# A change to a kernel

A Trainium2 kernel in raw Bass. Each change is traced through the code before it is run; then its result is given, and at the end why.

## The inputs

From the reference program:

~~~python
kernel_name = 'mk_prb_d2_jaxref_r8_58c9eb'
~~~

The reference program's inputs, by name, type and shape:

~~~text
L0_attn_hidden_states: float32 [2, 1024, 128]
L0_attn_q_w: float32 [768, 128]
L0_attn_k_w: float32 [768, 128]
L0_attn_v_w: float32 [192, 128]
L0_attn_a_w: float32 [6, 128]
L0_attn_b_w: float32 [6, 128]
L0_attn_g_w: float32 [192, 128]
L0_attn_o_w: float32 [128, 192]
L0_attn_conv_q_w: float32 [768, 4]
L0_attn_conv_k_w: float32 [768, 4]
L0_attn_conv_v_w: float32 [192, 4]
L0_attn_A_log: float32 [6]
L0_attn_dt_bias: float32 [6]
L0_attn_norm_weight: float32 [192]
L0_ffn_Wqkv: float32 [6, 128, 3072]
L0_ffn_q_scale: float32 [6, 64]
L0_ffn_k_scale: float32 [6, 64]
L0_ffn_Wo: float32 [6, 1024, 128]
L0_ffn_ln_g: float32 [6, 128]
L0_ffn_ln_b: float32 [6, 128]
L0_ffn_W1: float32 [6, 128, 682]
L0_ffn_b1: float32 [6, 682]
L0_ffn_W2: float32 [6, 341, 128]
L0_ffn_b2: float32 [6, 128]
L1_attn_Wq: float32 [128, 128]
L1_attn_bq: float32 [128]
L1_attn_Wk: float32 [128, 128]
L1_attn_bk: float32 [128]
L1_attn_Wv: float32 [128, 128]
L1_attn_bv: float32 [128]
L1_attn_Wo: float32 [128, 128]
L1_attn_bo: float32 [128]
L1_ffn_col_emb: float32 [16, 128]
L1_ffn_gate_w1: float32 [128, 64]
L1_ffn_gate_b1: float32 [64]
L1_ffn_gate_w2: float32 [64, 16]
L1_ffn_gate_b2: float32 [16]
L1_ffn_W_cols: float32 [16, 128, 32]
L1_ffn_b_cols: float32 [16, 32]
L1_ffn_proj_w: float32 [512, 128]
L1_ffn_proj_b: float32 [128]
L1_ffn_ln_g: float32 [128]
L1_ffn_ln_b: float32 [128]
~~~

## The kernel

This version passes the check below. Parts that the changes do not touch are left out, as marked.

~~~python
from contextlib import ExitStack
from dataclasses import dataclass
import numpy as np
import concourse.bass as bass
from concourse import mybir
F32 = mybir.dt.float32
BF16 = mybir.dt.bfloat16
I32 = mybir.dt.int32
ALU = mybir.AluOpType
ACT = mybir.ActivationFunctionType
AX = mybir.AxisListType.X
P = 128
BATCH, SEQ, D = 2, 1024, 128
NT = BATCH * SEQ // P
TB = SEQ // P
NEG = -1e30
EXP_MAX = 87.0
def buffers(nc, ctx):
    taken = []
    def sb(name, shape, dt=F32):
        return ctx.enter_context(nc.sbuf_tensor(name, shape, dt))
    def ps(name, shape, dt=F32):
        return ctx.enter_context(nc.psum_tensor(name, shape, dt))
    def sem(name):
        taken.append(nc.alloc_semaphore(name))
        return taken[-1]
# ... lines 27 to 45 left out
        last = eng.tensor_tensor(y, tmp, y, ALU.mult)
# ... lines 47 to 49 left out
def normalise(nc, x, xn, xnT, ident, tag, begin_loads):
    GT = 4
    with ExitStack() as ctx:
        sb, ps, sem = buffers(nc, ctx)
# ... lines 54 to 91 left out
def gated_delta(nc, x, xn, ident, identb, dram, load_inputs):
    with ExitStack() as ctx:
        sb, ps, sem = buffers(nc, ctx)
# ... lines 95 to 98 left out
        logdecay = sb("logdecay", [P, NT, GH])
        decay = sb("decay", [P, 3, NT, GH])
        rinv = sb("rinv", [P, 2 * GH, NT])
        cleared = sem("cleared")
        with ExitStack() as first:
# ... lines 104 to 110 left out
            tri = wsb("d_tri", [P, 3, P])
# ... lines 112 to 117 left out
            with nc.Block() as block:
# ... lines 119 to 122 left out
                def _(pool):
                    pool.memset(xnT[:, :, 0:KCONV - 1], 0.0)
                    pool.memset(vT[:], 0.0).then_inc(cleared, 1)
                    pool.wait_ge(cleared, 1)
# ... lines 127 to 132 left out
GH, HK, HV, KCONV = 6, 128, 32, 4
# ... lines 134 to 136 left out
LEVELS = 7
FIRST, LAST = 4, LEVELS - 1
BLK = 1 << FIRST
# ... lines 140 to 143 left out
AMT = 4
def delta_inputs(nc, ident, xnT, qT, kT, vT, gate, beta, rinv, decay, weights):
    beta, logdecay = beta
    with ExitStack() as ctx:
        sb, ps, sem = buffers(nc, ctx)
        w_qkv, w_abg, w_conv, dt_bias, a_log, tri, w_ld = weights
# ... lines 150 to 164 left out
        sums = norms[1]
        init = sem("d_init")
# ... lines 167 to 185 left out
        def rows(f):
# ... lines 187 to 195 left out
        def _(pe):
            pe.wait_ge(w_ld, 96)
            pe.wait_ge(init, 1)
            with pe.Fori(0, BATCH) as b:
                for f in range(NBLK):
# ... lines 201 to 209 left out
                    if f >= 2:
# ... lines 211 to 215 left out
                        for c in range(SEQ // 512):
                            mm = pe.matmul(norms[c][0:2 * GH, :], unit[:, 2 * GH - 1 - head:4 * GH - 1 - head],
                                           sqd[f % 2][:, 512 * c:512 * c + 512], start=(head == 0), stop=(head == 2 * GH - 1),
                                           skip_group_check=True)
# ... lines 220 to 238 left out
        def _(act):
            act.wait_ge(init, 1)
            act.wait_ge(w_ld, 96)
            with act.Fori(0, BATCH) as b:
# ... lines 243 to 265 left out
                for c in range(2):
                    last = act.activation(ssqT[:, bass.ds(b, 1), 512 * c:512 * c + 512].rearrange("p a t -> p (a t)"),
                                          norms[c][0:2 * GH, :], ACT.Copy)
                last.then_inc(norm_rdy, 1)
            for t in range(NT):
                act.wait_ge(z_done, t + 1)
                act.activation(gate[:, t, :], zp[t % 2][:, 2 * GH:2 * GH + VD], ACT.Silu)
                act.activation(zab[:, t, :], zp[t % 2][:, 0:2 * GH], ACT.Copy).then_inc(z_rdy, 1)
            act.wait_ge(z_rdy, NT)
            act.wait_ge(gate_step, 1)
            act.activation(beta[:], beta[:], ACT.Exp, scale=-1.0).then_inc(act_step, 1)
            act.activation(a_log[:], a_log[:], ACT.Exp).then_inc(act_step, 1)
            act.wait_ge(gate_step, 3)
            act.activation(e1[:], s1[:], ACT.Exp, scale=-1.0).then_inc(act_step, 1)
            act.wait_ge(sums_done, 1)
            act.activation(decay[:].rearrange("p a t h -> p (a t h)"), sums[:, 0:3 * SMALL], ACT.Exp).then_inc(act_step, 1)
            act.wait_ge(act_step, 4)
        @block.vector
        def _(dve):
            dve.memset(unit[:], 0.0).then_inc(unit_rdy, 1)
            dve.wait_ge(unit_rdy, 1)
            dve.memset(unit[:, 2 * GH - 1:2 * GH], 1.0).then_inc(init, 1)
# ... lines 288 to 292 left out
            with dve.Fori(0, BATCH) as b:
                for f in range(NBLK):
                    i = b * NBLK + f
                    m = rows(f)
# ... lines 297 to 314 left out
            def over(row):
                return row[:].rearrange("p (o h) -> p o h", o=1).to_broadcast([P, NT, GH])
            dve.wait_ge(z_rdy, NT)
            step(dve.tensor_scalar(beta[:], zab[:, :, GH:2 * GH], -EXP_MAX, None, ALU.max))
            step(dve.tensor_tensor(za[:], zab[:, :, 0:GH], over(dt_bias), ALU.add))
# ... lines 320 to 330 left out
            step(dve.scalar_tensor_tensor(pl[:], pl[:], 2.0, za[:], ALU.mult, ALU.add))
            step(dve.scalar_tensor_tensor(logdecay[:], pl[:], -1.0, over(a_log), ALU.mult, ALU.mult))
            assert steps == GATE_G - 1
            step(dve.tensor_scalar(logdecay[:], logdecay[:], NEG, None, ALU.max))
            step(dve.tensor_scalar(beta[:], beta[:], 1.0, None, ALU.add))
            step(dve.reciprocal(beta[:], beta[:]))
        @block.gpsimd
        def _(pool):
            pool.wait_ge(ssq_rdy, 1)
            flat = rinv[:].rearrange("p f t -> p (f t)")
            rsqrt(pool, flat, ssq[:], rs_tmp[:], 0.0, 1e-6, rinv_step, 0, tick["pool"])
            pool.wait_ge(rinv_step, RSQRT_STEPS)
            pool.tensor_scalar(rinv[:, 0:GH, :], rinv[:, 0:GH, :], float(HK) ** -0.5, None, ALU.mult).then_inc(rinv_rdy, 1)
            pool.wait_ge(rinv_rdy, 1)
def delta_chunks(nc, spare, ident, identb, kqT, vT, gate, beta, logdecay, rinv, decay, dram):
    with ExitStack() as ctx:
# ... lines 347 to 353 stand in the diff
        minus = sb("c_minus", [P, NT, GH])
# ... lines 355 to 370 stand in the diff
        kn = carved(0, GH, P)
        bv = [carved(GH * P + VD * i, GH, HV) for i in range(2)]
        out = [carved(GH * P + VD * (2 + i), GH, HV) for i in range(2)]
# ... lines 374 to 394 stand in the diff
        def place(m):
            return m % BATCH, m % BATCH * TB + m // BATCH
        def tokens(m):
            b, t = place(m)
# ... lines 399 to 423 stand in the diff
            return bass.AP(tensor=matrix.tensor, offset=0, ap=[[BLK * (P + 1), PROBS], [P, BLK], [1, BLK]])
# ... lines 425 to 441 stand in the diff
                    sp.wait_ge(bm_ld, 16 * (m - 1))
                sp.dma_start(rows_of(lower_out[m % 2]), amt[m % AMT][:, :, 0, :]).then_inc(ao_done, 16)
                sp.wait_ge(ao_done, 16 * (m + 1))
                if m >= 2:
                    sp.wait_ge(bx_rdy, m - 1)
                sp.dma_start(bm[m % 2][:], diagonal_of(lower_out[m % 2])).then_inc(bm_ld, 16)
# ... lines 448 to 460 stand in the diff
                    blocks_in(m + 1)
                inverses_back(m)
        @block.tensor
        def _(pe):
            def turn_values(m):
                if has(m - 2):
                    pe.wait_ge(kn_rdy, 2 * (m - 2) + 1)
                else:
                    pe.wait_ge(gt_rdy, 2 * (m + 2) + 1)
                for c, (c0, cn) in enumerate(VB):
                    mm = pe.transpose(g_ps[1][:, c0:c0 + cn], vT[0:cn, c, tokens(m)], ident[0:cn, 0:cn])
                mm.then_inc(v_done, 1)
            def turn_keys(m, a):
                if has(m + 4):
                    pe.wait_ge(gt_rdy, 2 * (m + 4) + a + 1)
                elif has(m + 3):
                    pe.wait_ge(amt_rdy, PAIRS * (m + 3) + a + 2)
                elif a == 0 and has(m + 1):
                    pe.wait_ge(bv_rdy, m + 2)
                else:
                    pe.wait_ge(kn_rdy, 2 * m - 1 + a)
                for k in range(HALF):
                    mm = pe.transpose(heads(g_ps[1 - a])[:, k, :], kqT[:, 0, HALF * a + k, tokens(m)], ident[:])
                mm.then_inc(kT_done, 1)
            def decays(m, a):
                pe.wait_ge(m1_rdy, m + 1)
                if m >= 1:
                    pe.wait_ge(amt_rdy, PAIRS * (m - 1) + a + 2)
                bank = heads(g_ps[1 - a])
                pe.matmul(bank, identb[:], causal[:].rearrange("p (o t) -> p o t", o=1).to_broadcast([P, HALF, P]),
                          start=True, stop=False, skip_group_check=True)
                pe.matmul(bank, tri[:, 1, :], m1[:, half(a), :], start=False, stop=True, skip_group_check=True)\
                  .then_inc(gam_done, 1)
            def products(m, p):
                if p == 0:
                    pe.wait_ge(gt_rdy, 2 * m + 2)
                    if m >= 4:
                        pe.wait_ge(kn_rdy, 2 * (m - 4) + 2)
                elif p == 1 and m >= 2:
                    pe.wait_ge(bv_rdy, m - 1)
                elif p == 2:
                    pe.wait_ge(amt_rdy, PAIRS * m + 1)
                for k in range(2):
                    h = 2 * p + k
# ... lines 505 to 547 stand in the diff
                if p == 0 and m >= 1:
                    pe.wait_ge(s_rdy, m)
                    pe.wait_ge(o_rdy, m)
                for h in (2 * p, 2 * p + 1):
                    for a in range(2):
                        mm = pe.matmul(s_ps[:, VD * a + HV * h:VD * a + HV * h + HV], kqT[:, a, h, tokens(m)], state[b][:, h, :],
                                       start=True, stop=True, skip_group_check=True)
# ... lines 555 to 561 stand in the diff
                mm.then_inc(x_done, 1)
            def to_state(m, p):
                pe.wait_ge(x_rdy, m + 1)
                pe.wait_ge(kn_rdy, 2 * m + 2)
                for h in (2 * p, 2 * p + 1):
                    pe.matmul(s_ps[:, VD + HV * h:VD + HV * h + HV], kn[:, h, :], xd[:, h, :], start=True, stop=True, skip_group_check=True)
                    mm = pe.matmul(s_ps[:, HV * h:HV * h + HV], amt[m % AMT][:, h, 1, :], xs[:, h, :], start=True, stop=True,
                                   skip_group_check=True)
                mm.then_inc(od_done, 1)
# ... lines 571 to 629 stand in the diff
                    act.wait_ge(od_done, PAIRS * m)
                act.activation(kn[:, half(a), :], heads(g_ps[1 - a]), ACT.Copy).then_inc(kn_rdy, 1)
            def decay_factors(m, a):
                act.wait_ge(gam_done, 2 * m + a + 1)
# ... lines 634 to 657 stand in the diff
                t = place(m)[1]
                po = s_ps[:, 0:2 * VD].rearrange("p (a h v) -> p a h v", a=2, h=GH)
                dve.wait_ge(po_done, PAIRS * m + PAIRS)
                if m >= 2:
                    dve.wait_ge(out_rdy, m - 1)
                dve.tensor_tensor(out[m % 2], po[:, 1], per_head(decay[:, 0], m, HV), ALU.mult)
                if m >= 1:
                    dve.wait_ge(x_done, 2 * m)
                dve.wait_ge(bv_rdy, m + 1)
                for h in range(GH):
                    last = dve.scalar_tensor_tensor(rhs[:, h, :], po[:, 0, h, :], minus[:, t, h:h + 1], bv[m % 2][:, h, :], ALU.mult, ALU.add)
                last.then_inc(r_rdy, 1)
            def solution(m):
                x = heads(s_ps, HV, GH)
                dve.wait_ge(x_done, 2 * m + 2)
                if m >= 1:
                    dve.wait_ge(od_done, PAIRS * m)
                dve.tensor_copy(xs, x)
                dve.tensor_tensor(xd[:], x, per_head(fade, m, HV), ALU.mult).then_inc(x_rdy, 1)
            def advance(m):
                b = place(m)[0]
                dve.wait_ge(od_done, PAIRS * m + PAIRS)
                dve.wait_ge(s_dec, m + 1)
                dve.wait_ge(r_rdy, m + 1)
                dve.tensor_tensor(state[b][:], heads(s_ps, HV, GH, VD), state[b][:], ALU.add).then_inc(s_rdy, 1)
                dve.tensor_tensor(out[m % 2], heads(s_ps, HV, GH), out[m % 2], ALU.add).then_inc(o_rdy, 1)
            def take_values(m):
                dve.wait_ge(v_done, m + 1)
                if m >= 2:
                    dve.wait_ge(r_rdy, m - 1)
                dve.tensor_tensor(bv[m % 2], heads(g_ps[1], HV, GH), per_head(unnorm, m, HV), ALU.mult).then_inc(bv_rdy, 1)
            def weigh(m, p):
                dve.wait_ge(kq_done, PAIRS * m + p + 1)
# ... lines 691 to 699 stand in the diff
                    both = gt[:, h:h + 1, :].to_broadcast([P, 2, P])
# ... lines 701 to 721 stand in the diff
            dve.tensor_tensor(gain[:], gain[:], r_k, ALU.mult).then_inc(small_rdy, 1)
# ... lines 723 to 767 stand in the diff
            def block_inverse(m, lo, hi):
                mine = bx[m % 2]
                def step(ins, k):
                    ins.then_inc(bx_step, 1)
                    pool.wait_ge(bx_step, (2 * BLK - 1) * m + k)
                if lo == 0:
# ... lines 774 to 780 stand in the diff
                    factor = bm[m % 2][:, j, j + 1:BLK].rearrange("p (i o) -> p i o", o=1).to_broadcast([PROBS, n, w])
                    step(pool.tensor_tensor(bt[:, 0:n, 0:w], factor, mine[:, j:j + 1, 0:w].to_broadcast([PROBS, n, w]), ALU.mult), 2 * j + 2)
                    last = pool.tensor_tensor(mine[:, j + 1:BLK, 0:w], mine[:, j + 1:BLK, 0:w], bt[:, 0:n, 0:w], ALU.subtract)
                    step(last, 2 * j + 3)
                if hi == BLK - 1:
                    pool.sem_inc(bx_rdy, 1)
            def fade_state(m):
                b = place(m)[0]
                pool.wait_ge(po_done, PAIRS * m + PAIRS)
                if m >= 2:
                    pool.wait_ge(s_rdy, m - 1)
                pool.tensor_tensor(state[b][:], state[b][:], per_head(decay[:, 2], m, HV), ALU.mult).then_inc(s_dec, 1)
            def gated(m):
                t = place(m)[1]
                tile = gate[:, t, :].rearrange("p (h v) -> p h v", h=GH)
                pool.wait_ge(o_rdy, m + 1)
                pool.tensor_tensor(tile, out[m % 2], tile, ALU.mult).then_inc(out_rdy, 1)
            r_q = rinv[:, 0:GH, :].rearrange("p h (t o) -> p t h o", o=1).to_broadcast([P, NT, GH, HV])
            gates = gate[:].rearrange("p t (h v) -> p t h v", h=GH)
            pool.tensor_tensor(gates, gates, r_q, ALU.mult).then_inc(scaled, 1)
            pool.wait_ge(small_rdy, 4)
            pool.wait_ge(scaled, 1)
            for s in range(-3, UNITS + 1):
                if has(s - 1):
                    fade_state(s - 1)
                if has(s + 2):
                    block_inverse(s + 2, 0, BLK - 1)
                if has(s - 1):
                    gated(s - 1)
def delta_outputs(nc, x, ident, og, dram):
    PAIR, QUAD = 2, 4
    with ExitStack() as ctx:
        sb, ps, sem = buffers(nc, ctx)
# ... lines 814 to 820 left out
        tp = [ps(f"o_tp{i}", [P, PAIR, len(VB), P]) for i in range(3)]
        yp = [ps(f"o_yp{i}", [P, QUAD, D]) for i in range(NT // QUAD)]
        x_ld, w_ld, wo_rdy, ms_rdy, rs_rdy, tp_done, oT_rdy, y_done, x_rdy, tick = (sem("o_" + s) for s in (
            "x_ld", "w_ld", "wo_rdy", "ms_rdy", "rs_rdy", "tp_done", "oT_rdy", "y_done", "x_rdy", "tick"))
        block = ctx.enter_context(nc.Block())
        @block.sync
        def _(sp):
            sp.dma_start(wo[:], dram["d_wo"]).then_inc(w_ld, 16)
            for c, (c0, cn) in enumerate(VB):
                sp.dma_start(nw[0:cn, c:c + 1], dram["d_nw"][:, c0:c0 + cn].rearrange("o d -> d o")).then_inc(w_ld, 16)
            sp.dma_start(x[:], dram["x"].rearrange("(t p) d -> p t d", p=P)).then_inc(x_ld, 16)
        @block.vector
        def _(dve):
# ... lines 834 to 840 left out
            for t in range(NT):
                dve.wait_ge(y_done, QUAD * (t // QUAD) + QUAD)
                dve.scalar_tensor_tensor(x[:, t, :], yp[t // QUAD][:, t % QUAD, :], rstd[:, t:t + 1], x[:, t, :], ALU.mult, ALU.add)\
                   .then_inc(x_rdy, 1)
            dve.wait_ge(x_rdy, NT)
# ... lines 846 to 885 left out
def delta_constants():
    r, t = np.arange(P)[:, None], np.arange(P)[None, :]
    tri = np.stack([r <= t, r > t, np.ones((P, P), bool)], 1).astype(np.float32)
    causal = np.where(t < r, np.float32(NEG), np.float32(0))
    blocks = np.stack([(r // (2 * n) == t // (2 * n)) & (t % (2 * n) >= n) & (r % (2 * n) < n)
# ... lines 891 to 901 left out
DEPTH, HEADS, DH, WIN = 6, 16, 64, 32
# ... lines 903 to 916 left out
GT = 4
# ... lines 918 to 927 left out
def local_layers(nc, x, h0, ident, identb, dram):
    with ExitStack() as ctx:
        sb, ps, sem = buffers(nc, ctx)
# ... lines 931 to 967 left out
        const_ld = sem("l_const_ld")
        w_ld = [sem(f"l_w_ld{i}") for i in range(2)]
        tab_ld = [sem(f"l_tab_ld{i}") for i in range(2)]
        init = sem("l_init")
# ... lines 972 to 978 left out
        v_done, v_rdy, vw_rdy = (sem("l_" + s) for s in ("v_done", "v_rdy", "vw_rdy"))
        pT_done, pT_rdy, pv_done, oS_rdy, oT_done, oT_rdy, y_done, h_rdy = (sem("l_" + s) for s in (
            "pT_done", "pT_rdy", "pv_done", "oS_rdy", "oT_done", "oT_rdy", "y_done", "h_rdy"))
        x_done, x_rdy, st_rdy, mv_rdy, var_rdy, xn_rdy, xnT_done, xnT_rdy = (sem("l_" + s) for s in (
            "x_done", "x_rdy", "st_rdy", "mv_rdy", "var_rdy", "xn_rdy", "xnT_done", "xnT_rdy"))
        g_done, gl_rdy, a_done, u_rdy, f_done, f_rdy, edge_rdy, side_rdy = (sem("l_" + s) for s in (
# ... lines 985 to 998 left out
        def has(m):
            return 0 <= m < TILES
        @block.sync
        def _(sp):
            def weights(layer, part):
                c0, c1 = WPARTS[part]
                sp.dma_start(wts[layer % 2][:, c0:c1], dram["l_wts"][layer, :, c0:c1]).then_inc(w_ld[layer % 2], 16)
            def tables(layer):
                sp.dma_start(tab[layer % 2][:], dram["l_tables"]).then_inc(tab_ld[layer % 2], 16)
# ... lines 1008 to 1044 left out
        def _(pe):
# ... lines 1046 to 1102 left out
            def values(m):
# ... lines 1104 to 1118 left out
                for pair in range(HP):
                    for wd in range(NWIN):
                        for e in range(2):
# ... lines 1122 to 1126 left out
                            last = pe.matmul(O[e][WIN * wd:WIN * wd + WIN, DH * pair:DH * pair + DH],
                                             pT[r, pair, WIN * wd:WIN * wd + WIN], keys, start=True, stop=True,
                                             skip_group_check=True)
# ... lines 1130 to 1374 left out
        def _(dve):
# ... lines 1376 to 1405 left out
            def sums(m):
                dve.wait_ge(e_rdy, m + 1)
                dve.tensor_reduce(rs[m % 2][:].rearrange("p (e a) -> p e a", e=2), pn[m % 2][:].rearrange("p a e k -> p e a k"), AX,
                                  ALU.add).then_inc(rs_sum, 1)
                dve.wait_ge(rs_sum, m + 1)
                dve.reciprocal(rs[m % 2][:], rs[m % 2][:]).then_inc(rs_rdy, 1)
# ... lines 1412 to 1474 left out
            def result(k):
                g = k % 4
                part = x[:, GT * g:GT * g + GT, :].rearrange("p a d -> p (a d)")
# ... lines 1478 to 1526 left out
        def _(pool):
# ... lines 1528 to 1530 left out
            def scale(m):
# ... lines 1532 to 1606 left out
def local_layer_constants():
    half = np.arange(0, DH, 2, dtype=np.float32)
# ... lines 1609 to 1613 left out
    scale = np.concatenate([base[None, :] ** power[:, None]] * 2, -1).astype(np.float32)
# ... lines 1615 to 1621 left out
    mask = np.where(out | first, np.float32(NEG), np.float32(0))
# ... lines 1623 to 1638 left out
AH, AD = 16, D // 16
SPAN = 3 * P
QUADS, GROUP = 4, 4
VW, VS = 32, 16
RING = 3
def windowed_attention(nc, x, xn, xnT, ident, dram, load_mixture):
    with ExitStack() as ctx:
        sb, ps, sem = buffers(nc, ctx)
# ... lines 1647 to 1651 left out
        mask = sb("a_mask", [P, SPAN])
# ... lines 1653 to 1659 left out
        inv = sb("a_inv", [P, AH])
        on = sb("a_on", [P, D])
# ... lines 1662 to 1670 left out
        AHEAD, BANKS = 2, 3
# ... lines 1672 to 1678 left out
        t_ps = [ps(f"a_t{i}", [P, 512]) for i in range(BANKS)]
# ... lines 1680 to 1683 left out
        def has(t):
            return 0 <= t < NT
# ... lines 1686 to 1697 left out
        def _(pe):
# ... lines 1699 to 1729 left out
            def values(t, quads):
# ... lines 1731 to 1734 left out
                for j in quads:
                    for a in range(lo, hi + 1):
                        for g in range(GROUP):
                            h = GROUP * j + g
                            q0 = P * (1 - a)
                            mm = pe.matmul(o_ps[VW * g:VW * g + VW, P * j:P * j + P], v[:, t + a, VS * h:VS * h + VW],
                                           pT[(t + a) % RING][:, h, q0:q0 + P], start=(a == lo), stop=(a == hi),
                                           skip_group_check=True)
# ... lines 1743 to 1763 left out
            for c in range(NC):
                if c >= 2:
                    pe.wait_ge(v_rdy, c - 1)
                for k in range(4):
                    t = 4 * c + k
                    mm = pe.matmul(t_ps[c % 2][:, P * k:P * k + P], xnT[:, P * t:P * t + P], w[:, 2 * QUADS, :], start=True, stop=True,
                                   skip_group_check=True)
# ... lines 1771 to 1805 left out
        def _(act):
            act.wait_ge(bq_rdy, 1)
            for c in range(NC):
                for j in range(QUADS):
                    act.wait_ge(proj_done, 2 * (c * QUADS + j) + 1)
                    act.activation(qT[:, j, 512 * c:512 * c + 512], proj_ps[2 * (j % 2)][:], ACT.Identity, bias=bias_q[:, j:j + 1],
                                   scale=float(AD) ** -0.5).then_inc(q_rdy, 1)
# ... lines 1813 to 1836 left out
        def _(dve):
# ... lines 1838 to 1852 left out
            def divide(t):
                heads = m_ps[:].rearrange("q (h e) -> q h e", h=AH)
# ... lines 1855 to 1892 left out
        def _(pool):
# ... lines 1894 to 1896 left out
            def clear(t, j):
                lo, hi = near(t)
                heads = slice(GROUP * j, GROUP * j + GROUP)
                pool.wait_ge(p_rdy, AH * t + GROUP * j + GROUP)
                if lo == -1:
                    part = pT[t % RING][:, heads, 0:P]
                    last = pool.affine_select(out=part, in_=part, pattern=[[0, GROUP], [1, P]], compare_op=ALU.is_ge, fill=0.0,
                                              base=0, channel_multiplier=-1)
                if hi == 1:
                    part = pT[t % RING][:, heads, 2 * P:3 * P]
# ... lines 1907 to 1921 left out
def attention_constants():
    i, j = np.arange(P)[:, None], np.arange(P)[None, :]
    mask = np.stack([j < i, np.zeros((P, P), bool), j > i], 1)
# ... lines 1925 to 1942 left out
def mixture_weights(nc, ctx, dram):
    sb, ps, sem = buffers(nc, ctx)
# ... lines 1945 to 1949 left out
    rows = sb("m_rows", [P, 3, D])
# ... lines 1951 to 1961 left out
def column_mixture(nc, x, xn, xnT, ident, dram, mixture):
    with ExitStack() as ctx:
        sb, ps, sem = buffers(nc, ctx)
        w, pw, gw1, gw2, bcol = mixture.w, mixture.pw, mixture.gw1, mixture.gw2, mixture.bcol
        rows, emb, spread, order, loaded = mixture.rows, mixture.emb, mixture.spread, mixture.order, mixture.loaded
# ... lines 1967 to 1998 left out
        def over(small, n):
            return small.rearrange("p (t o) -> p t o", o=1).to_broadcast([P, small.shape[1], n])
# ... lines 2001 to 2015 left out
            def columns(g):
                for c in range(CB):
                    project(NG + g * CB + c, w[:, P * c:P * c + P], P, g)
# ... lines 2019 to 2212 left out
        sb, ps, sem = buffers(nc, ctx)
        x = sb("x", [P, NT, D])
        xn = sb("xn", [P, NT, D])
        ident = sb("ident", [P, P])
# ... lines 2217 to 2244 left out
    tri, causal, blocks = delta_constants()
# ... lines 2246 to 2264 left out
    dram = {k: nc.dram_tensor("in_" + k, a.shape, mybir.dt.from_np(a.dtype), kind="ExternalInput").ap() for k, a in arrays.items()}
# ... lines 2266 to 2269 left out
~~~

## The check

Each version is built for the chip and then run in the instruction-level simulator with its race detector on. The run must end, and the outputs must be finite and agree with the reference within bounds. A version can fail by a data race, a semaphore race, a deadlock, NaN or inf, wrong values, a read of memory that it has not written, or a refusal by the build. The simulator fills memory that was never written with NaN and refuses most reads of bytes that still belong to an earlier tile.

## Change 1, to the kernel above

~~~diff
--- before.py
+++ after.py
@@ -347,7 +347,8 @@
         sb, ps, sem = buffers(nc, ctx)
         tri = sb("c_tri", [P, 3, P])
         causal = sb("c_causal", [P, P], BF16)
-        blocks = sb("c_blocks", [P, LAST - FIRST, P], BF16)
+        blocks = sb("c_blocks", [P, P], BF16)
+        second = sb("c_second", [P, 2])
         gain = sb("c_gain", [P, NT, GH])
         fade = sb("c_fade", [P, NT, GH])
         unnorm = sb("c_unnorm", [P, NT, GH])
@@ -355,16 +356,19 @@
         m1 = sb("c_m1", [P, GH, P])
         gt = sb("c_gt", [P, GH, P])
         amt = [sb(f"c_amt{i}", [P, GH, 2, P]) for i in range(AMT)]
-        atm = [sb(f"c_atm{i}", [P, GH, P]) for i in range(LAST - FIRST)]
-        inv = [sb(f"c_inv{i}", [P, GH, P]) for i in range(2)]
+        inv16 = [sb(f"c_inv16_{i}", [P, GH, BLK]) for i in range(2)]
+        ic = [sb(f"c_ic{i}", [P, GH, 2 * BLK]) for i in range(2)]
+        icT = [sb(f"c_icT{i}", [P, GH, 2 * BLK]) for i in range(2)]
+        u4 = sb("c_u4", [P, GH, 2 * BLK])
+        u5 = sb("c_u5", [P, GH, 2 * BLK])
+        u6 = sb("c_u6", [P, GH, P // 2])
+        upper = sb("c_upper", [P // 2, GH, P // 2])
         invT = [sb(f"c_invT{i}", [P, GH, P]) for i in range(2)]
-        u = sb("c_u", [P, GH, P // 2])
         eye = sb("c_eye", [PROBS, BLK, BLK])
         bm = [sb(f"c_bm{i}", [PROBS, BLK, BLK]) for i in range(2)]
         bx = [sb(f"c_bx{i}", [PROBS, BLK, BLK]) for i in range(2)]
         bt = sb("c_bt", [PROBS, BLK, BLK])
         lower_out = [nc.dram_tensor(f"c_lower_out{i}", (GH, P + 1, P), F32).ap() for i in range(2)]
-        first_in = [nc.dram_tensor(f"c_first_in{i}", (GH, P + 1, P), F32).ap() for i in range(2)]
         state = [sb(f"c_state{i}", [P, GH, HV]) for i in range(BATCH)]
         def carved(at, n, width):
             return spare[:, at:at + n * width].rearrange("p (h v) -> p h v", h=n)
@@ -374,21 +378,22 @@
         rhs = carved(GH * P + VD * 4, GH, HV)
         xs = carved(GH * P + VD * 5, GH, HV)
         xd = sb("c_xd", [P, GH, HV])
-        level_ps = [ps(f"c_level{a}", [P, 512]) for a in range(2)]
-        t_ps = [ps(f"c_tps{a}", [P, 512]) for a in range(2)]
+        low_ps = ps("c_low", [P, 512])
+        left_ps = ps("c_left", [P, 512])
         g_ps = [ps(f"c_gps{i}", [P, 512]) for i in range(2)]
         s_ps = ps("c_sps", [P, 512])
-        (const_ld, small_rdy, scaled, init, cleared, m1_rdy, v_done, bv_rdy, gam_done, gt_rdy, kq_done, amt_rdy, atm_rdy,
-         ao_done, bm_ld, bx_step, bx_rdy, xo_done, inv_ld,
-         u_done, u_rdy, w_done, t_rdy, ttf_rdy, tt_done, tt_rdy, kT_done, kn_rdy, po_done, r_rdy, x_done, x_rdy,
+        (const_ld, small_rdy, scaled, init, m1_rdy, v_done, bv_rdy, gam_done, gt_rdy, kq_done, amt_rdy,
+         ao_done, bm_ld, bx_step, bx_rdy, inv_ld, ic_step, ic_rdy,
+         u_done, u_rdy, w_done, t_rdy, up_rdy, tt_rdy, ttf_rdy, kT_done, kn_rdy, po_done, r_rdy, x_done, x_rdy,
          od_done, s_dec, s_rdy, o_rdy, out_rdy) = (sem("c_" + s) for s in (
-            "const_ld small_rdy scaled init cleared m1_rdy v_done bv_rdy gam_done gt_rdy kq_done amt_rdy atm_rdy "
-            "ao_done bm_ld bx_step bx_rdy xo_done inv_ld "
-            "u_done u_rdy w_done t_rdy ttf_rdy tt_done tt_rdy kT_done kn_rdy po_done r_rdy x_done x_rdy "
+            "const_ld small_rdy scaled init m1_rdy v_done bv_rdy gam_done gt_rdy kq_done amt_rdy "
+            "ao_done bm_ld bx_step bx_rdy inv_ld ic_step ic_rdy "
+            "u_done u_rdy w_done t_rdy up_rdy tt_rdy ttf_rdy kT_done kn_rdy po_done r_rdy x_done x_rdy "
             "od_done s_dec s_rdy o_rdy out_rdy").split())
         UNITS = BATCH * TB
         HALF = GH // 2
         PAIRS = GH // 2
+        TILE = 2 * BLK
         block = ctx.enter_context(nc.Block())
         def has(m):
             return 0 <= m < UNITS
@@ -399,25 +404,10 @@
             return slice(P * t, P * t + P)
         def half(a):
             return slice(HALF * a, HALF * a + HALF)
+        def strip(g):
+            return slice(TILE * g, TILE * g + TILE)
         def heads(bank, n=P, k=HALF, at=0):
             return bank[:, at:at + k * n].rearrange("p (h t) -> p h t", h=k)
-        def pieces(a):
-            return heads(level_ps[a], P // 2)
-        def corrections(a):
-            return heads(level_ps[a], P // 2, HALF, HALF * P // 2)
-        def columns(x, l, odd):
-            lead = " ".join("abc"[:len(x.shape) - 1])
-            x = x.rearrange(f"{lead} (n e s) -> {lead} n e s", e=2, s=1 << l)
-            return x[..., odd, :]
-        def blocked(x, l):
-            lead = " ".join("abc"[:len(x.shape) - 1])
-            return x.rearrange(f"{lead} (n s) -> {lead} n s", s=1 << l)
-        def at_level(m, l, a):
-            return 2 * (LAST - FIRST + 1) * m + 2 * (l - FIRST) + a + 1
-        def at_turn(m, l, a):
-            return 2 * (LAST - FIRST + 1) * m + 2 * (l - FIRST + 1) + a + 1
-        def at_change(m, l, a):
-            return 2 * (LAST - FIRST) * m + 2 * (l - FIRST) + a + 1
         def rows_of(matrix):
             return bass.AP(tensor=matrix.tensor, offset=0, ap=[[P, P], [(P + 1) * P, GH], [1, P]])
         def diagonal_of(matrix):
@@ -425,17 +415,16 @@
         def per_head(small, m, n):
             t = place(m)[1]
             return small[:, t:t + 1, :].rearrange("p o h -> p h o").to_broadcast([P, GH, n])
+        u4_ps, w4_ps, w4T_ps = heads(low_ps, BLK, GH), heads(left_ps, BLK, GH), heads(left_ps, BLK, GH, GH * BLK)
+        u5_ps, w5_ps, w5T_ps = heads(low_ps, TILE, GH), heads(left_ps, TILE, GH), heads(left_ps, TILE, GH, GH * TILE)
+        u6_ps, w6_ps = heads(low_ps, P // 2, GH), heads(left_ps, P // 2, GH)
         @block.sync
         def _(sp):
             sp.dma_start(tri[:], dram["d_tri"]).then_inc(const_ld, 16)
             sp.dma_start(causal[:], dram["d_causal"]).then_inc(const_ld, 16)
-            sp.dma_start(blocks[:], dram["d_blocks"][:, FIRST:LAST, :]).then_inc(const_ld, 16)
+            sp.dma_start(blocks[:], dram["d_blocks"][:, FIRST, :]).then_inc(const_ld, 16)
             sp.dma_start(eye[:], dram["ident"][0:BLK, 0:BLK].rearrange("(o i) c -> o i c", o=1).broadcast_to([PROBS, BLK, BLK]))\
               .then_inc(const_ld, 16)
-            sp.wait_ge(cleared, 1)
-            for i in range(2):
-                sp.dma_start(rows_of(first_in[i]), inv[0][:]).then_inc(xo_done, 16)
-            sp.wait_ge(xo_done, 32)
             def blocks_in(m):
                 sp.wait_ge(amt_rdy, PAIRS * m + PAIRS)
                 if m >= 2:
@@ -448,13 +437,9 @@
             def inverses_back(m):
                 sp.wait_ge(bx_rdy, m + 1)
                 if m >= 2:
-                    sp.wait_ge(inv_ld, 16 * (m - 1))
-                sp.dma_start(diagonal_of(first_in[m % 2]), bx[m % 2][:]).then_inc(xo_done, 16)
-                sp.wait_ge(xo_done, 32 + 16 * (m + 1))
-                if m >= 2:
-                    sp.wait_ge(u_done, at_level(m - 2, LAST, 1))
-                    sp.wait_ge(tt_done, at_turn(m - 2, LAST - 1, 1))
-                sp.dma_start(inv[m % 2][:], rows_of(first_in[m % 2])).then_inc(inv_ld, 16)
+                    sp.wait_ge(ic_rdy, m - 1)
+                for h in range(GH):
+                    sp.dma_start(inv16[m % 2][:, h, :], bx[m % 2][P // BLK * h:P // BLK * (h + 1), :, :]).then_inc(inv_ld, 16)
             blocks_in(0)
             for m in range(UNITS):
                 if has(m + 1):
@@ -505,43 +490,53 @@
                     mm = pe.matmul(g_ps[p % 2][:, 2 * P * k:2 * P * k + 2 * P], kqT[:, 0, h, tokens(m)], kqT[:, :, h, tokens(m)],
                                    start=True, stop=True, skip_group_check=True)
                 mm.then_inc(kq_done, 1)
-            def lower(m, l, a):
-                if l < LAST:
-                    pe.wait_ge(atm_rdy, (LAST - FIRST) * m + l - FIRST + 1)
-                if l == FIRST:
-                    pe.wait_ge(inv_ld, 16 * (m + 1))
-                    if m >= 1:
-                        pe.wait_ge(ttf_rdy, 2 * (m - 1) + a + 1)
-                else:
-                    pe.wait_ge(t_rdy, at_change(m, l - 1, a))
-                for k in range(HALF):
-                    h, bank = HALF * a + k, pieces(a)
-                    if l < LAST:
-                        mm = pe.matmul(bank[:, k, :], atm[l - FIRST][:, h, :], columns(inv[m % 2][:, h, :], l, 0), start=True, stop=True,
+            def lower4(m):
+                pe.wait_ge(ic_rdy, m + 1)
+                for h in range(GH):
+                    for g in range(P // TILE):
+                        r = strip(g)
+                        mm = pe.matmul(u4_ps[r, h, :], amt[m % AMT][r, h, 0, r], ic[m % 2][r, h, 0:BLK], start=True, stop=True,
                                        skip_group_check=True)
-                    else:
-                        mm = pe.matmul(bank[P // 2:P, k, :], amt[m % AMT][0:P // 2, h, 0, P // 2:P], inv[m % 2][0:P // 2, h, 0:P // 2],
+                mm.then_inc(u_done, 1)
+            def left4(m):
+                pe.wait_ge(u_rdy, 3 * m + 1)
+                pe.wait_ge(ttf_rdy, m)
+                for h in range(GH):
+                    for g in range(P // TILE):
+                        r = strip(g)
+                        pe.matmul(w4_ps[r, h, :], icT[m % 2][r, h, :], u4[r, h, 0:BLK], start=True, stop=True, skip_group_check=True)
+                        mm = pe.matmul(w4T_ps[r, h, :], u4[r, h, :], icT[m % 2][r, h, BLK:TILE], start=True, stop=True,
+                                       skip_group_check=True)
+                mm.then_inc(w_done, 1)
+            def lower5(m):
+                pe.wait_ge(t_rdy, 2 * m + 1)
+                for h in range(GH):
+                    for g in (0, 2):
+                        mm = pe.matmul(u5_ps[strip(g + 1), h, :], amt[m % AMT][strip(g), h, 0, strip(g + 1)], ic[m % 2][strip(g), h, :],
                                        start=True, stop=True, skip_group_check=True)
                 mm.then_inc(u_done, 1)
-            def turn_inverse(m, l, a):
-                if l < FIRST:
-                    pe.wait_ge(inv_ld, 16 * (m + 1))
-                else:
-                    pe.wait_ge(t_rdy, at_change(m, l, a))
-                for k in range(HALF):
-                    mm = pe.transpose(heads(t_ps[a])[:, k, :], inv[m % 2][:, HALF * a + k, :], ident[:])
-                mm.then_inc(tt_done, 1)
-            def left(m, l, a):
-                pe.wait_ge(u_rdy, at_level(m, l, a))
-                pe.wait_ge(tt_rdy, at_turn(m, l - 1, a))
-                for k in range(HALF):
-                    h = HALF * a + k
-                    w = corrections(a)
-                    if l < LAST:
-                        mm = pe.matmul(w[:, k, :], invT[m % 2][:, h, :], u[:, h, :], start=True, stop=True, skip_group_check=True)
-                    else:
-                        mm = pe.matmul(w[0:P // 2, k, :], u[P // 2:P, h, :], invT[m % 2][P // 2:P, h, P // 2:P], start=True, stop=True,
-                                       skip_group_check=True)
+            def left5(m):
+                pe.wait_ge(u_rdy, 3 * m + 2)
+                for h in range(GH):
+                    pe.matmul(w5_ps[strip(1), h, :], icT[m % 2][strip(1), h, :], u5[strip(1), h, :], start=True, stop=True,
+                              skip_group_check=True)
+                    for g in (0, 2):
+                        mm = pe.matmul(w5T_ps[strip(g), h, :], u5[strip(g + 1), h, :], icT[m % 2][strip(g + 1), h, :],
+                                       start=True, stop=True, skip_group_check=True)
+                mm.then_inc(w_done, 1)
+            def lower6(m):
+                pe.wait_ge(t_rdy, 2 * m + 2)
+                pe.wait_ge(up_rdy, m + 1)
+                for h in range(GH):
+                    mm = pe.matmul(u6_ps[P // 2:P, h, :], amt[m % AMT][0:P // 2, h, 0, P // 2:P], upper[:, h, :], start=True, stop=True,
+                                   skip_group_check=True)
+                mm.then_inc(u_done, 1)
+            def left6(m):
+                pe.wait_ge(u_rdy, 3 * m + 3)
+                pe.wait_ge(tt_rdy, m + 1)
+                for h in range(GH):
+                    mm = pe.matmul(w6_ps[0:P // 2, h, :], u6[P // 2:P, h, :], invT[m % 2][P // 2:P, h, P // 2:P], start=True, stop=True,
+                                   skip_group_check=True)
                 mm.then_inc(w_done, 1)
             def from_state(m, p):
                 b = place(m)[0]
@@ -555,7 +550,7 @@
                 mm.then_inc(po_done, 1)
             def solve(m, a):
                 pe.wait_ge(r_rdy, m + 1)
-                pe.wait_ge(ttf_rdy, 2 * m + a + 1)
+                pe.wait_ge(ttf_rdy, m + 1)
                 for h in range(HALF * a, HALF * a + HALF):
                     mm = pe.matmul(s_ps[:, HV * h:HV * h + HV], invT[m % 2][:, h, :], rhs[:, h, :], start=True, stop=True,
                                    skip_group_check=True)
@@ -571,59 +566,68 @@
             pe.wait_ge(const_ld, 64)
             pe.wait_ge(init, 1)
             for s in range(-3, UNITS + 1):
-                for p in range(PAIRS):
-                    if has(s + 2):
-                        products(s + 2, p)
+                if has(s):
+                    lower4(s)
+                if has(s + 2):
+                    products(s + 2, 0)
+                if has(s - 1):
+                    from_state(s - 1, 0)
+                if has(s):
+                    left4(s)
+                for p in (1, 2):
                     if has(s - 1):
                         from_state(s - 1, p)
+                if has(s):
+                    lower5(s)
+                if has(s + 2):
+                    products(s + 2, 1)
+                if has(s):
+                    left5(s)
+                if has(s + 2):
+                    products(s + 2, 2)
+                for a in range(2):
+                    if has(s - 1):
+                        solve(s - 1, a)
+                if has(s):
+                    lower6(s)
                 if has(s + 3):
                     decays(s + 3, 0)
-                for a in range(2):
-                    if has(s):
-                        turn_inverse(s, FIRST - 1, a)
+                if has(s - 1):
+                    turn_keys(s - 1, 0)
+                if has(s):
+                    left6(s)
                 if has(s + 3):
                     decays(s + 3, 1)
-                for a in range(2):
-                    if has(s):
-                        lower(s, FIRST, a)
+                if has(s - 1):
+                    turn_keys(s - 1, 1)
+                for p in range(PAIRS):
                     if has(s - 1):
-                        turn_keys(s - 1, a)
-                for a in range(2):
-                    if has(s):
-                        left(s, FIRST, a)
-                    if has(s - 1):
-                        solve(s - 1, a)
-                for a in range(2):
-                    if has(s):
-                        lower(s, FIRST + 1, a)
-                        turn_inverse(s, FIRST, a)
-                    if has(s - 1):
-                        to_state(s - 1, a)
-                for a in range(2):
-                    if has(s):
-                        left(s, FIRST + 1, a)
-                    if a == 0 and has(s - 1):
-                        to_state(s - 1, 2)
+                        to_state(s - 1, p)
                 if has(s + 1):
                     turn_values(s + 1)
-                for a in range(2):
-                    if has(s):
-                        lower(s, LAST, a)
-                        turn_inverse(s, FIRST + 1, a)
-                for a in range(2):
-                    if has(s):
-                        left(s, LAST, a)
         @block.scalar
         def _(act):
-            def keep_lower(m, l, a):
-                rows = slice(0, P) if l < LAST else slice(P // 2, P)
-                act.wait_ge(u_done, at_level(m, l, a))
-                act.activation(u[rows, half(a), :], pieces(a)[rows], ACT.Copy).then_inc(u_rdy, 1)
-            def keep_turned(m, l, a):
-                act.wait_ge(tt_done, at_turn(m, l, a))
-                if l < FIRST and m >= 2:
+            def keep_lower4(m):
+                act.wait_ge(u_done, 3 * m + 1)
+                act.activation(u4[:, :, 0:BLK], u4_ps, ACT.Copy, scale=second[:, 1:2]).then_inc(u_rdy, 1)
+            def keep_upper(m):
+                act.wait_ge(t_rdy, 2 * m + 1)
+                act.activation(upper[strip(0), :, 0:TILE], ic[m % 2][strip(0)], ACT.Copy)
+                act.activation(upper[strip(1), :, TILE:2 * TILE], ic[m % 2][strip(1)], ACT.Copy).then_inc(up_rdy, 1)
+            def keep_lower5(m):
+                act.wait_ge(u_done, 3 * m + 2)
+                for g in (1, 3):
+                    last = act.activation(u5[strip(g)], u5_ps[strip(g)], ACT.Copy)
+                last.then_inc(u_rdy, 1)
+            def keep_diagonal(m):
+                if m >= 2:
                     act.wait_ge(x_done, 2 * (m - 1))
-                act.activation(invT[m % 2][:, half(a), :], heads(t_ps[a]), ACT.Copy).then_inc(tt_rdy, 1)
+                for g in range(P // TILE):
+                    last = act.activation(invT[m % 2][strip(g), :, strip(g)], icT[m % 2][strip(g)], ACT.Copy)
+                last.then_inc(tt_rdy, 1)
+            def keep_lower6(m):
+                act.wait_ge(u_done, 3 * m + 3)
+                act.activation(u6[P // 2:P], u6_ps[P // 2:P], ACT.Copy).then_inc(u_rdy, 1)
             def keep_keys(m, a):
                 act.wait_ge(kT_done, 2 * m + a + 1)
                 if m >= 1:
@@ -634,24 +638,22 @@
                 if m >= 1:
                     act.wait_ge(amt_rdy, PAIRS * m)
                 act.activation(gt[:, half(a), :], heads(g_ps[1 - a]), ACT.Exp).then_inc(gt_rdy, 1)
+            act.wait_ge(init, 1)
             for s in range(-3, UNITS + 1):
+                if has(s):
+                    keep_lower4(s)
+                    keep_upper(s)
+                    keep_lower5(s)
+                    keep_diagonal(s)
+                    keep_lower6(s)
                 if has(s + 3):
                     decay_factors(s + 3, 0)
-                for a in range(2):
-                    if has(s):
-                        keep_turned(s, FIRST - 1, a)
+                if has(s - 1):
+                    keep_keys(s - 1, 0)
                 if has(s + 3):
                     decay_factors(s + 3, 1)
-                for a in range(2):
-                    if has(s):
-                        keep_lower(s, FIRST, a)
-                    if has(s - 1):
-                        keep_keys(s - 1, a)
-                for l in range(FIRST + 1, LAST + 1):
-                    for a in range(2):
-                        if has(s):
-                            keep_lower(s, l, a)
-                            keep_turned(s, l - 1, a)
+                if has(s - 1):
+                    keep_keys(s - 1, 1)
         @block.vector
         def _(dve):
             def residual(m):
@@ -691,9 +693,8 @@
                 dve.wait_ge(gt_rdy, 2 * m + 2)
                 if m >= AMT:
                     dve.wait_ge(od_done, PAIRS * (m - AMT + 1))
-                    dve.wait_ge(atm_rdy, (LAST - FIRST) * (m - AMT + 1))
                     dve.wait_ge(ao_done, 16 * (m - AMT + 1))
-                    dve.wait_ge(u_done, at_level(m - AMT, LAST, 1))
+                    dve.wait_ge(u_done, 3 * (m - AMT + 1))
                 t = place(m)[1]
                 for k in range(2):
                     h = 2 * p + k
@@ -701,21 +702,42 @@
                     last = dve.scalar_tensor_tensor(amt[m % AMT][:, h], g_ps[p % 2][:, 2 * P * k:2 * P * k + 2 * P].rearrange("p (a t) -> p a t", a=2),
                                                     gain[:, t, h:h + 1], both, ALU.mult, ALU.mult)
                 last.then_inc(amt_rdy, 1)
-            def change(m, l, a):
-                dve.wait_ge(w_done, at_level(m, l, a))
-                w = corrections(a)
-                if l < LAST:
-                    part = columns(inv[m % 2][:, half(a), :], l, 0)
-                    dve.tensor_tensor(part, part, blocked(w, l), ALU.subtract).then_inc(t_rdy, 1)
-                else:
-                    part = invT[m % 2][0:P // 2, half(a), P // 2:P]
-                    dve.tensor_tensor(part, part, w[0:P // 2], ALU.subtract).then_inc(ttf_rdy, 1)
+            def build(m):
+                dve.wait_ge(inv_ld, 16 * GH * (m + 1))
+                for e in range(2):
+                    last = dve.tensor_scalar(ic[m % 2][:, :, BLK * e:BLK * e + BLK], inv16[m % 2][:], second[:, e:e + 1], None, ALU.mult)
+                last.then_inc(ic_step, 1)
+                dve.wait_ge(ic_step, m + 1)
+                dve.transpose(icT[m % 2][:].rearrange("p h c -> p (h c)"), ic[m % 2][:].rearrange("p h c -> p (h c)")).then_inc(ic_rdy, 1)
+            def change4(m):
+                dve.wait_ge(w_done, 3 * m + 1)
+                part = ic[m % 2][:, :, 0:BLK]
+                dve.tensor_tensor(part, part, w4_ps, ALU.subtract)
+                part = icT[m % 2][:, :, BLK:TILE]
+                dve.tensor_tensor(part, part, w4T_ps, ALU.subtract).then_inc(t_rdy, 1)
+            def change5(m):
+                dve.wait_ge(w_done, 3 * m + 2)
+                dve.tensor_scalar(upper[strip(1), :, 0:TILE], w5_ps[strip(1)], -1.0, None, ALU.mult)
+                for g in (0, 2):
+                    last = dve.tensor_scalar(invT[m % 2][strip(g), :, strip(g + 1)], w5T_ps[strip(g)], -1.0, None, ALU.mult)
+                last.then_inc(t_rdy, 1)
+            def change6(m):
+                dve.wait_ge(w_done, 3 * m + 3)
+                dve.tensor_scalar(invT[m % 2][0:P // 2, :, P // 2:P], w6_ps[0:P // 2], -1.0, None, ALU.mult).then_inc(ttf_rdy, 1)
+            def over(mask):
+                return mask.rearrange("p (o t) -> p o t", o=1).to_broadcast([P, GH, P])
+            def sums(m):
+                if m >= 1:
+                    dve.wait_ge(gam_done, 2 * m)
+                dve.tensor_tensor(m1[:], over(tri[:, 0, :]), per_head(logdecay, m, P), ALU.mult).then_inc(m1_rdy, 1)
             r_k = rinv[:, GH:2 * GH, :].rearrange("p h t -> p t h")
-            dve.memset(inv[0][:], 0.0).then_inc(cleared, 1)
             dve.tensor_tensor(gain[:], beta[:], r_k, ALU.mult).then_inc(small_rdy, 1)
             for b in range(BATCH):
-                last = dve.memset(state[b][:], 0.0)
-            last.then_inc(init, 1)
+                dve.memset(state[b][:], 0.0)
+            for i in range(2):
+                dve.memset(invT[i][:], 0.0)
+            dve.memset(u4[:], 0.0)
+            dve.memset(upper[:], 0.0)
             dve.tensor_scalar(minus[:], decay[:, 0], -1.0, None, ALU.mult)
             dve.reciprocal(unnorm[:], r_k).then_inc(small_rdy, 1)
             dve.wait_ge(small_rdy, 2)
@@ -723,45 +745,36 @@
             dve.wait_ge(small_rdy, 3)
             dve.tensor_tensor(fade[:], gain[:], decay[:, 1], ALU.mult).then_inc(small_rdy, 1)
             dve.wait_ge(small_rdy, 4)
-            def over(mask):
-                return mask.rearrange("p (o t) -> p o t", o=1).to_broadcast([P, GH, P])
-            def sums(m):
-                if m >= 1:
-                    dve.wait_ge(gam_done, 2 * m)
-                dve.tensor_tensor(m1[:], over(tri[:, 0, :]), per_head(logdecay, m, P), ALU.mult).then_inc(m1_rdy, 1)
-            def level(m, l):
-                dve.wait_ge(amt_rdy, PAIRS * m + PAIRS)
-                if m >= 1:
-                    dve.wait_ge(u_done, at_level(m - 1, l, 1))
-                dve.tensor_tensor(atm[l - FIRST][:], amt[m % AMT][:, :, 0, :], over(blocks[:, l - FIRST, :]), ALU.mult).then_inc(atm_rdy, 1)
             dve.wait_ge(const_ld, 64)
+            dve.tensor_reduce(second[:, 0:1], blocks[:], AX, ALU.max).then_inc(small_rdy, 1)
+            dve.wait_ge(small_rdy, 5)
+            dve.tensor_scalar(second[:, 1:2], second[:, 0:1], -1.0, 1.0, ALU.mult, ALU.add).then_inc(init, 1)
+            dve.wait_ge(init, 1)
             sums(0)
             for s in range(-3, UNITS + 1):
-                for p in range(PAIRS):
-                    if has(s + 2):
-                        weigh(s + 2, p)
+                if has(s + 2):
+                    weigh(s + 2, 0)
+                if has(s):
+                    change4(s)
                 if has(s - 1):
                     residual(s - 1)
-                for a in range(2):
-                    if has(s):
-                        change(s, FIRST, a)
+                if has(s + 2):
+                    weigh(s + 2, 1)
+                if has(s):
+                    change5(s)
+                if has(s + 2):
+                    weigh(s + 2, 2)
                 if has(s - 1):
                     solution(s - 1)
-                if has(s + 1):
-                    level(s + 1, FIRST)
-                for a in range(2):
-                    if has(s):
-                        change(s, FIRST + 1, a)
+                if has(s):
+                    change6(s)
+                if has(s + 4):
+                    sums(s + 4)
                 if has(s - 1):
                     advance(s - 1)
                 if has(s + 1):
                     take_values(s + 1)
-                    level(s + 1, FIRST + 1)
-                if has(s + 4):
-                    sums(s + 4)
-                for a in range(2):
-                    if has(s):
-                        change(s, LAST, a)
+                    build(s + 1)
             dve.wait_ge(out_rdy, UNITS)
         @block.gpsimd
         def _(pool):
@@ -774,7 +787,7 @@
                     pool.wait_ge(const_ld, 64)
                     pool.wait_ge(bm_ld, 16 * (m + 1))
                     if m >= 2:
-                        pool.wait_ge(xo_done, 32 + 16 * (m - 1))
+                        pool.wait_ge(inv_ld, 16 * GH * (m - 1))
                     step(pool.tensor_copy(mine[:], eye[:]), 1)
                 for j in range(lo, hi):
                     n, w = BLK - 1 - j, j + 1
~~~

### Trace

1. Hunks in order.
 - Buffers: `blocks` shrinks to [P,P]. `second`, `inv16`, `ic`, `icT`, `u4`, `u5`, `u6` and `upper` are added. `atm`, `inv`, `u` and `first_in` go.
 - PSUM: `level_ps` and `t_ps` (4 banks) become `low_ps` and `left_ps` (2 banks).
 - Semaphores: `cleared`, `atm_rdy`, `xo_done`, `tt_done` go; `ic_step`, `ic_rdy`, `up_rdy` come.
 - SP: the trip through DRAM becomes six DMAs per unit into `inv16`.
 - PE: `lower4/left4/lower5/left5/lower6/left6`, in a new order. ACT: five `keep_*`. DVE: `build`, `change4/5/6`, a new order. Pool: its wait moves to `inv_ld`.

2. Space. Per partition, `atm`+`inv`+`u` free 6144+6144+1536 bytes. The additions are 768+1536+1536+768+768+1536+1536 plus 8. SBUF and PSUM both shrink.

3. Inverse load. `bx` problems are 8h+block: `diagonal_of` steps 16·129, and a head is 129·128 = 8·16·129. Source `bx[8h:8h+8]` is [8,16,16] and the destination is [128,16], 2048 elements each; row i of block b lands on partition 16b+i. Does the differing shape break it? The source takes its partitions from dim 0 and no later dim steps a partition. The Trainium skill lets the two sides' dims be split differently (k must divide both slowest dims, here 8 and 128, so 8). Whether the builder demands equal shapes is not stated; this remains a small risk.

4. `inv_ld` counts 96 per unit. `build(m)` waits 96(m+1). Could unit m+1's DMAs fill the count for m? The Trainium skill warns that two DMAs in flight on one semaphore can do this. `inverses_back(m+1)` needs `bx_rdy` m+2, `ic_rdy` m, and no wait names unit m's completion. Unit m's DMAs are issued after `bx_rdy` m+1, and between that and m+2 lie 31 dependent Pool ops, `step` waiting after each, plus the Pool waits of another step. The window is formal and does not open at those times. It stays as a residual chance of B or C. Reuse: `inv16[m%2]` waits `ic_rdy` m-1, which is `build(m-2)`; `bx` waits 96(m-1), units 0..m-2. The counts are right.

5. `second`. Level 4 of `blocks` has n=16, so row r holds a one exactly when r%32<16. The max gives column 0, and 1-x gives column 1. The wait on `small_rdy` 5 matches gain 1, unnorm 2, then 3, fade 4, reduce 5. `const_ld` 64 is four DMAs. ACT, PE and DVE all wait `init`, whose increment follows the memsets on DVE.

6. Level 16. `ic` columns 0:16 hold rows of the first half, 16:32 of the second: block diagonal. `dve.transpose` on [128,192] turns each 32×32 block alone, which the Trainium skill says is what VectorE does, so strip g, head h becomes its own transpose in `icT`. `ic_step` orders the read. `lower4` yields amtᵀ·ic over the full strip; first-half rows are unwanted and the scale `second[:,1:2]` zeros them; `u4[:,:,16:32]` is zero by memset. `left4`: w4 = ic·u4, so X21 = -w4; w4T is its transpose with 32 rows, of which 16 are zero. All 128 partitions of `u4_ps`, `w4_ps` and `w4T_ps` are written before the full reads. Columns: 96, and 96+96.

7. Levels 32 and 64. `lower5` writes strips 1 and 3, the only ones read. `left5` writes w5 in strip 1 and w5T in strips 0 and 2; columns 192+192=384. `upper` is ic of strip 0, zero, -w5, ic of strip 1: the inverse of the first 64 rows. `lower6` gives A21·X11 on partitions 64:128. `left6` gives (X22·u6)ᵀ with `invT[64:128,:,64:128]`, made of two diagonal strips, the `change5` strip for g=2, and memset zeros. `change6` writes the upper-right quarter negated. The algebra holds, and `invT` is complete at `ttf_rdy` m+1.

8. Row tiles and quadrants. `lower4` and `left4` use (g,g). `lower5` uses rows 0→quadrant 1 and 2→3. `left5` uses row 1→quadrants 1 and 0, and 3→2. No bank × quadrant takes two row tiles within one group, and between groups stands a wait. Each PSUM operand of DVE is the only one in its instruction.

9. Bank reuse. `low_ps`: `lower5` follows `left4`, which waited `u_rdy` 3m+1; `lower6` follows `left5`, which waited 3m+2; `lower4(m+1)` follows `left6`, which waited 3m+3. `left_ps`: `left5` follows `lower5`'s `t_rdy` 2m+1; `left6` follows `lower6`'s 2m+2; `left4(m+1)` waits `ttf_rdy` m+1. Closed.

10. SBUF reuse. `build(m)` overwrites `ic[m%2]` of m-2. DVE had passed `change6(m-2)`, whose `left6` waited `tt_rdy`, and before it `lower6` waited `up_rdy`, so both ACT readers were done. `change5(m)` writes `invT[m%2]` after `left5(m)`; `solve(m-2)` stands earlier on PE, whose matmuls complete in order. `keep_diagonal` waits `x_done` 2(m-1). `weigh` waits `u_done` 3(m-3), which is `lower6(m-4)`, replacing the `atm` wait with its own readers covered.

11. `g_ps` under the new PE order. Bank 1: product 1, decays 0, keys 0, values; bank 0: products 0 and 2, decays 1, keys 1. For s=0: `products(2,1)` waits `bv_rdy` 1, the values turned at s=-1; `decays(3,0)` waits `amt_rdy` 8; `turn_values(1)` waits `gt_rdy` 7. For s=5: `turn_keys(4,0)` waits `gt_rdy` 17, `turn_values(6)` waits `kn_rdy` 9. For s=16: `turn_keys(15,0)` falls to `kn_rdy` 29. Every reader is covered.

12. Deadlock, middle step s. `lower4` needs `build(s)` from DVE's step s-1. `left4` needs ACT's first item. `change4` follows `weigh(s+2,0)`, whose product precedes `left4`. `residual` needs `from_state` 0..2, placed before `lower5`. `change5` needs `left5`, which needs `keep_lower5`. `solve` follows `products(s+2,2)`, which needs only weigh 0. `decays(s+3,0)` needs `weigh(s+2,1)` and `sums(s+3)` from the step before. `left6` stands after `turn_keys(s-1,0)`, which needs ACT's decay factor, which needs weigh 2, all earlier. `sums(s+4)` needs `decays(s+3,1)`. `build(s+1)` needs `inverses_back(s+1)`, after `blocks_in(s+2)`, which needs weigh 2 of this step. Pool's inverse of s+1 ran a step earlier. At s=-1, `build(0)` follows `blocks_in(1)`, which needs `amt_rdy` 6, given by `weigh(1,2)` just before. No cycle.

13. Stale names: `level`, `pieces`, `at_level`, `atm`, `xo_done` no longer appear in the printed chunk code. `over` and `sums` now precede `sums(0)`.

14. Forecast: a pass. The riskiest new access is the `inv16` load and its shared semaphore; `dve.wait_ge(inv_ld, 16 * GH * (m + 1))` closes the read, with the caveat of step 4. The remaining doubts are that overlap and the unequal DMA shapes at build.

Verdict before the run: it passes the check (chance of passing: 77 in 100).

### Result

The version failed with a semaphore race.

~~~text
SemaphoreRace: SP (I-1450) increments semaphore 117:c_inv_ld from 1440 to 1456 and is not ordered after DVE (I-5831)'s wait for it >= 1440, which can be met by SP (I-1442) (incremented it to 1360), SP (I-1443) (incremented it to 1376), SP (I-1444) (incremented it to 1392), SP (I-1445) (incremented it to 1408), SP (I-1446) (incremented it to 1424), SP (I-1447) (incremented it to 1440) and also by SP (I-1443) (incremented it to 1376), SP (I-1444) (incremented it to 1392), SP (I-1445) (incremented it to 1408), SP (I-1446) (incremented it to 1424), SP (I-1447) (incremented it to 1440) and this update: on hardware the wait may pass after either.
~~~

## Trying a fix

Step 4 names this overlap. SP I-1442 to I-1447 load unit 14; I-1450 starts unit 15, which no `blocks_in(16)` precedes. DVE's wait for 1440 is `build(14)`. `inverses_back(15)` must therefore wait `ic_rdy` 15; its `ic_rdy` 14 covers only `build(13)`.

~~~diff
--- before.py
+++ after.py
@@ -437,6 +437,6 @@
             def inverses_back(m):
                 sp.wait_ge(bx_rdy, m + 1)
-                if m >= 2:
-                    sp.wait_ge(ic_rdy, m - 1)
+                if m >= 1:
+                    sp.wait_ge(ic_rdy, m)
                 for h in range(GH):
                     sp.dma_start(inv16[m % 2][:, h, :], bx[m % 2][P // BLK * h:P // BLK * (h + 1), :, :]).then_inc(inv_ld, 16)
~~~

`ic_rdy` m follows `build(m-1)`'s wait for `inv_ld` 96m, so each increment of unit m comes after that wait and the six loads it counted. The stronger wait still protects `inv16`. No cycle arises: for m below 15, `blocks_in(m+1)` already needs DVE's later `weigh(m+1,2)`, and `build(14)` needs only unit 14. A hidden fault in values or in another semaphore remains possible. Chance of passing: 85 in 100.

The patched version passed the check.

The passing run confirms that `ic_rdy` m orders unit m's loads after `build(m-1)`; it does not show chip behaviour, as the patched version was not run on a chip. The patch cures the fault. It adds an order only at m = 15: earlier trips had this order already. "Must therefore wait `ic_rdy` 15" is too strong: an SP wait for `inv_ld` 1440 would also order those increments.

## Why change 1 failed

For a wait for at least a count, an uncounted increment that could otherwise stand in for a counted one is safe only when ordered after the wait or after the increments that the wait counted. Unit 15's loads had neither order.

Before the change, SP's DMA into `first_in` and its `xo_done` wait stood between two units' `inv_ld` loads. The Trainium skill's DMA page says that a semaphore write lands after every earlier write of its engine. By that page's rule the access patterns as written put these DMAs on all 16 engines, so the `xo_done` wait implied that the earlier load had finished. The change removed that trip.

On a chip, the same page says that DMAs in flight on one semaphore can fill each other's count, and reports stale data measured. By its rule k = 8 here, so each load adds 8 at once. A chip could therefore read stale `inv16`; whether unit 15's 31 Pool steps leave that window open was not run.

The trace in hindsight. Step 4 reached the right place and let it go. It asked whether unit m+1's DMAs could fill unit m's count, then answered with durations: "The window is formal and does not open at those times." Time taken by 31 Pool operations is not an order.

Its "no wait names unit m's completion" is true of the waits in `inverses_back`, but the step did not look for an indirect order. For m+1 up to 14 one exists through `blocks_in(m + 2)`, `amt_rdy` and DVE's queue. Running SP's last trip by hand, with `if has(m + 1)` false at m = 15, would have left only `bx_rdy` 16 and `ic_rdy` 14, neither of which follows `build(14)`. Step 14's claim that `build`'s wait "closes the read" is false for m = 14.

The other doubt, unequal source and destination shapes in step 3, did not stop the build: the failing version reached the race check, and the patched version keeps the same load shapes.

To carry over. When a wait for at least a count does not count every increment of its semaphore, find for each uncounted increment that could stand in for a counted one what orders it after that wait or after the increments that the wait counted, and repeat this for the last loop trip, where a guarded call that supplied the order may be skipped. A long duration between them is no substitute.
